# A change to a kernel

A Trainium2 kernel in Tile for eight cores. Each change is traced through the code before it is run; then its result is given, and at the end why.

## The inputs

From the reference program:

~~~python
kernel_name = 'mk_flamingo_gated_d1_seqx_r8_4a287d'
~~~

The reference program's inputs, by name, type and shape, before any split over the cores:

~~~text
x: bfloat16 [8, 128, 256]
ctx_2048: bfloat16 [8, 128, 256]
g_xattn: bfloat16 [1]
g_ffn: bfloat16 [1]
L0_xattn_ssm_kernel: bfloat16 [16, 256]
L0_xattn_D: bfloat16 [16]
L0_ffn_gating_w: bfloat16 [256, 8]
L0_ffn_w1: bfloat16 [8, 256, 1024]
L0_ffn_b1: bfloat16 [8, 1024]
L0_ffn_w2: bfloat16 [8, 1024, 256]
L0_ffn_b2: bfloat16 [8, 256]
~~~

## The kernel

This version passes the check below.

~~~python
import numpy as np
import ml_dtypes
from concourse import mybir
import concourse.bass as bass
BF = mybir.dt.bfloat16
F16 = mybir.dt.float16
F32 = mybir.dt.float32
U32 = mybir.dt.uint32
ALU = mybir.AluOpType
ACT = mybir.ActivationFunctionType
ALL = ("core_a", "core_b", "hbm")
CAP = 320
NT = 384
def input_shard_spec():
    return {
        "x": (None, ALL, None),
        "ctx_2048": (None, ALL, None),
        "L0_xattn_ssm_kernel": (ALL, None),
        "L0_xattn_D": (ALL,),
        "L0_ffn_w1": (ALL, None, None),
        "L0_ffn_b1": (ALL, None),
        "L0_ffn_w2": (ALL, None, None),
        "L0_ffn_b2": (ALL, None),
    }
def _consts():
    p = np.arange(128)
    return -(p[:, None] >= p[None, :]).astype(np.float32).astype(ml_dtypes.bfloat16)
def _consts16():
    iota = np.broadcast_to(np.arange(NT, dtype=np.float32), (128, NT))
    eye = np.eye(128, dtype=np.float32)
    return np.concatenate([eye, iota], axis=1).astype(np.float16)
def _consts32():
    p = np.arange(128, dtype=np.float32)
    last = np.where(p < CAP - 256, p + 257, 5000.0).astype(np.float32)
    cols = [p + 1, p + 129, last] + [np.full(128, i, np.float32) for i in range(8)]
    return np.stack(cols, axis=1).astype(np.float32)
def kernel(tc, ins, outs):
    with tc.manual_schedule():
        _body(tc, ins, outs)
def _body(tc, ins, outs):
    nc = tc.nc
    x, ctx = ins["x"], ins["ctx_2048"]
    kern, Dp = ins["L0_xattn_ssm_kernel"], ins["L0_xattn_D"]
    gw, w1, b1, w2, b2 = (ins["L0_ffn_" + k] for k in ("gating_w", "w1", "b1", "w2", "b2"))
    g1, g2 = ins["g_xattn"], ins["g_ffn"]
    out = outs[0]
    G = [list(range(8))]
    V, S, P, PE, SP = nc.vector, nc.scalar, nc.gpsimd, nc.tensor, nc.sync
    cbf = nc.inline_tensor(_consts(), name="cbf")
    c16 = nc.inline_tensor(_consts16(), name="c16")
    c32 = nc.inline_tensor(_consts32(), name="c32")
    with tc.sbuf_pool(name="sb", bufs=1) as sb, tc.psum_pool(name="ps", bufs=1) as ps:
        def st(shape, dt, name):
            return sb.tile(shape, dt, name=name)
        def pw(shape, dt, name):
            return ps.tile(shape, dt, name=name, tag="w", bufs=4)
        xs, cs = st([128, 256], BF, "xs"), st([128, 256], BF, "cs")
        ds = st([128, 2], BF, "ds")
        DI = st([128, 2, 128], BF, "DI")
        gs = st([128, 2], BF, "gs")
        K = st([128, 128], BF, "K")
        K16 = st([128, 128 + NT], F16, "K16")
        K32 = st([128, 11], F32, "K32")
        Wg = st([128, 2, 8], F16, "Wg")
        T = st([128, 768], BF, "T")
        kp = st([1, 2, 384], BF, "kp")
        gt = st([128, 2, 8], BF, "gt")
        W1 = st([128, 2, 1024], BF, "W1")
        W1c = st([128, 2, 1024], BF, "W1c")
        cmb = st([128, 1024], BF, "cmb")
        TD = st([128, 2, 128], BF, "TD")
        W2 = st([128, 8, 256], BF, "W2")
        b1r = st([8, 128], BF, "b1r")
        b2b = st([128, 256], BF, "b2b")
        ones = st([128, 128], BF, "ones")
        I = st([128, 128], BF, "I")
        eps = st([128, 1], F32, "eps")
        mean1 = st([128, 128], BF, "mean1")
        hT = st([128, 8, NT], BF, "hT")
        dum = ps.tile([128, 512], F32, name="dum", tag="dum")
        x2 = [ps.tile([128, 128], F32, name=f"x2{k}", tag=f"x2{k}") for k in range(2)]
        lg = ps.tile([128, 8], F32, name="lg", tag="lg")
        wm = st([128, 512], BF, "wm")
        def warm(n, cols=512):
            for _ in range(n):
                PE.matmul(dum[:, 0:cols], wm[:, 0:128], wm[:, 0:cols], start=True, stop=True)
        V.memset(wm[:], 0.0)
        V.memset(kp[:, :, 0:128], 0.0)
        V.memset(ones[:], 1.0)
        SP.dma_start(out=kp[0:1, :, 128:384], in_=kern[:, :].rearrange("(o h) l -> o h l", o=1))
        SP.dma_start(out=xs[:], in_=x[:, :, :].rearrange("b c l -> c b l"))
        SP.dma_start(out=cs[:], in_=ctx[:, :, :].rearrange("b c l -> c b l"))
        kps = kp[0:1, :, :]
        src = bass.AP(tensor=kps.tensor, offset=kps.offset + 128, ap=[list(kps.ap[0]), [-1, 128], [1, 640]])
        SP.dma_start(out=T[:, 0:640], in_=src)
        SP.dma_start(out=K32[:], in_=c32[:, :])
        SP.dma_start(out=K[:], in_=cbf[:, :])
        SP.dma_start(out=W1[:], in_=w1[0, :, :].rearrange("(k p) h -> p k h", p=128))
        SP.dma_start(out=K16[:], in_=c16[:, :])
        SP.dma_start(out=W2[:], in_=w2[0, :, :].rearrange("(k p) d -> p k d", p=128))
        SP.dma_start(out=b1r[:], in_=b1[0, :].rearrange("(k p) -> k p", p=128))
        SP.dma_start(out=b2b[:], in_=b2[0:1, :].broadcast_to([128, 256]))
        S.preload_act_table_set("natural_log_exp_and_others")
        P.dma_start(out=gs[:, 0:1], in_=g1[:].rearrange("(o h) -> o h", o=1).broadcast_to([128, 1]))
        P.dma_start(out=ds[:], in_=Dp[:].rearrange("(o h) -> o h", o=1).broadcast_to([128, 2]))
        P.affine_select(I[:], ones[:], pattern=[[-1, 128]], compare_op=ALU.is_equal, fill=0.0, base=0, channel_multiplier=1)
        P.dma_start(out=gt[:], in_=gw[:, :].rearrange("(k p) e -> p k e", p=128))
        P.dma_start(out=gs[:, 1:2], in_=g2[:].rearrange("(o h) -> o h", o=1).broadcast_to([128, 1]))
        V.memset(eps[:], 1e-5)
        V.memset(mean1[:], -1.0 / 256.0)
        gf = st([128, 2], F32, "gf")
        tg = st([128, 2], F32, "tg")
        def gate_a(k):
            c = slice(k, k + 1)
            V.tensor_scalar(gf[:, c], gs[:, c], 30.0, 2.0, ALU.min, ALU.mult)
            S.activation(gf[:, c], gf[:, c], ACT.Exp)
        def gate_b(k):
            c = slice(k, k + 1)
            V.tensor_scalar(gf[:, c], gf[:, c], 1.0, None, ALU.add)
            V.reciprocal(gf[:, c], gf[:, c])
            V.tensor_scalar(tg[:, c], gf[:, c], -2.0, 1.0, ALU.mult, ALU.add)
        bst = st([128, 6], F32, "bst")
        mv = st([128, 2], F32, "mv")
        rs = st([128, 1], F32, "rs")
        q = st([128, 256], BF, "q")
        cT = st([128, 2, 128], BF, "cT")
        xT = st([128, 2, 128], BF, "xT")
        qT = st([128, 2, 128], BF, "qT")
        def transposes(src_t):
            pt = pw([128, 2, 128], BF, "pt")
            for k in range(2):
                PE.transpose(pt[:, k, :], src_t[:, k * 128 : (k + 1) * 128], I[:])
            return pt
        warm(7)
        V.bn_stats(bst[:], xs[:])
        gate_a(0)
        V.bn_aggr(mv[:], bst[:])
        S.activation(rs[:], mv[:, 1:2], ACT.Ln, bias=eps[:])
        S.activation(rs[:], rs[:], ACT.Exp, scale=-0.5)
        gate_b(0)
        P.tensor_tensor(
            DI[:], I[:].unsqueeze(1).broadcast_to([128, 2, 128]), ds[:].unsqueeze(2).broadcast_to([128, 2, 128]), ALU.mult
        )
        ptc = transposes(cs)
        S.copy(cT[:], ptc[:])
        kv = [[st([128, 8, 8, 8], BF, f"kv{m}{h}") for h in range(2)] for m in range(2)]
        cTv = cT[:].rearrange("p m (h i b) -> p m h i b", h=2, b=8)
        def mkkv(m, h, eng):
            a = cTv[:, m, h].unsqueeze(2).broadcast_to([128, 8, 8, 8])
            bq = cTv[:, m, h].unsqueeze(1).broadcast_to([128, 8, 8, 8])
            eng.tensor_tensor(kv[m][h][:], a, bq, ALU.mult)
        mkkv(0, 0, V)
        V.tensor_tensor(rs[:], rs[:], tg[:, 0:1], ALU.mult)
        V.tensor_scalar(q[:], xs[:], mv[:, 0:1], rs[:], ALU.subtract, ALU.mult)
        mkkv(1, 1, P)
        mkkv(0, 1, V)
        mkkv(1, 0, V)
        TA = T[:].rearrange("p (h w) -> p h w", h=2)[:, :, 0:128]
        P.tensor_tensor(TD[:], TA, DI[:], ALU.add)
        cm = pw([128, 8], F32, "cm")
        PE.matmul(cm[:], mean1[:], gt[:, 0, :], start=True, stop=False)
        PE.matmul(cm[:], mean1[:], gt[:, 1, :], start=False, stop=True)
        ptx = transposes(xs)
        ncs = st([128, 8], F32, "ncs")
        S.copy(ncs[:], cm[:])
        S.copy(xT[:], ptx[:])
        warm(1)
        ptq = transposes(q)
        P.tensor_tensor(Wg[:], gt[:], ncs[:].unsqueeze(1).broadcast_to([128, 2, 8]), ALU.add)
        S.copy(qT[:], ptq[:])
        qTv = qT[:].rearrange("p m (h i b) -> p m h i b", h=2, b=8)
        Pm = [st([128, 8, 2, 8, 8], BF, f"Pm{l}") for l in range(2)]
        ysb = [[st([128, 8, 8, 8], BF, f"ysb{l}{h}") for h in range(2)] for l in range(2)]
        def kvf(m, h):
            return kv[m][h][:].rearrange("p i j b -> p (i j b)")
        def conv(l, h):
            y = pw([128, 8, 8, 8], F32, "y")
            yf = y[:].rearrange("p i j b -> p (i j b)")
            if l == 0:
                PE.matmul(yf, DI[:, h, :], kvf(0, h), start=True, stop=False)
                PE.matmul(yf, TA[:, h, :], kvf(0, h), start=False, stop=True)
            else:
                PE.matmul(yf, T[:, 384 * h + 128 : 384 * h + 256], kvf(0, h), start=True, stop=False)
                PE.matmul(yf, TD[:, h, :], kvf(1, h), start=False, stop=True)
            return y
        def qmul(l, h, y, act):
            src = y
            if act:
                S.copy(ysb[l][h][:], y[:])
                src = ysb[l][h]
            qq = qTv[:, l, h].unsqueeze(2).broadcast_to([128, 8, 8, 8])
            V.tensor_tensor(Pm[l][:, :, h], src[:], qq, ALU.mult)
        y00 = conv(0, 0)
        y01 = conv(0, 1)
        y10 = conv(1, 0)
        y11 = conv(1, 1)
        qmul(0, 0, y00, False)
        qmul(0, 1, y01, True)
        xb = st([128, 256], BF, "xb")
        def lhs(l, i):
            return Pm[l][:, i].rearrange("p h j b -> p (h j b)")
        def project(l):
            for i in range(8):
                PE.matmul(lg[:], lhs(l, i), Wg[:, l, :], start=False, stop=(l == 1 and i == 7))
            for i in range(8):
                PE.matmul(x2[l][:], lhs(l, i), I[:], start=False, stop=(i == 7))
        for l in range(2):
            PE.matmul(x2[l][:], xT[:, l, :], I[:], start=True, stop=False)
            PE.matmul(lg[:], xT[:, l, :], Wg[:, l, :], start=(l == 0), stop=False)
        qmul(1, 0, y10, True)
        project(0)
        S.copy(ysb[1][1][:], y11[:])
        S.copy(xb[:, 0:128], x2[0][:])
        V.tensor_tensor(Pm[1][:, :, 1], ysb[1][1][:], qTv[:, 1, 1].unsqueeze(2).broadcast_to([128, 8, 8, 8]), ALU.mult)
        project(1)
        cw = []
        for k in range(2):
            c = pw([128, 512], F32, "cw")
            for j in range(2):
                PE.matmul(c[:], mean1[:], W1[:, j, k * 512 : k * 512 + 512], start=(j == 0), stop=(j == 1))
            cw.append(c)
        warm(1)
        bst2 = st([128, 2, 6], F32, "bst2")
        mv2 = st([128, 2], F32, "mv2")
        rs2 = st([128, 1], F32, "rs2")
        mx = st([128, 8], F32, "mx")
        ix = st([128, 8], U32, "ix")
        eq = st([128, 8, 2], BF, "eq")
        mk = st([128, 8], F32, "mk")
        nr = st([128, 8, 1], F32, "nr")
        io8 = K32[:, 3:11]
        P.memset(hT[:, :, CAP:NT], 0.0)
        V.bn_stats(bst2[:, 0, :], xb[:, 0:128])
        V.max(mx[:], lg[:])
        S.copy(xb[:, 128:256], x2[1][:])
        V.max_index(ix[:], mx[:], lg[:])
        V.tensor_tensor(
            eq[:],
            io8.unsqueeze(2).broadcast_to([128, 8, 2]),
            ix[:, 0:2].unsqueeze(1).broadcast_to([128, 8, 2]),
            ALU.is_equal,
        )
        V.bn_stats(bst2[:, 1, :], xb[:, 128:256])
        V.tensor_tensor(mk[:], eq[:, :, 0], eq[:, :, 1], ALU.add)
        V.bn_aggr(mv2[:], bst2[:])
        S.activation(rs2[:], mv2[:, 1:2], ACT.Ln, bias=eps[:])
        S.activation(rs2[:], rs2[:], ACT.Exp, scale=-0.5)
        S.copy(cmb[:, 0:512], cw[0][:])
        S.copy(cmb[:, 512:1024], cw[1][:])
        def center(c, eng):
            cc_ = slice(256 * c, 256 * c + 256)
            eng.tensor_tensor(W1c[:, :, cc_], W1[:, :, cc_], cmb[:, cc_].unsqueeze(1).broadcast_to([128, 2, 256]), ALU.add)
        nb = st([128, 1], F32, "nb")
        E = st([128, 8], F32, "E")
        Sm = st([128, 1], F32, "Sm")
        E2 = st([128, 8], F32, "E2")
        den = st([128, 1], F32, "den")
        wt = st([128, 8, 1], F32, "wt")
        def weights():
            yield V.tensor_tensor(E2[:], E[:], mk[:], ALU.mult)
            yield V.reduce_sum(den[:], E2[:], axis=mybir.AxisListType.X)
            yield V.scalar_tensor_tensor(den[:], Sm[:], 1e-8, den[:], ALU.mult, ALU.add)
            yield V.reciprocal(den[:], den[:])
            yield V.tensor_scalar(wt[:, :, 0], E2[:], den[:], tg[:, 1:2], ALU.mult, ALU.mult)
        mr = st([128, 8, 2], BF, "mr")
        xr = st([128, 8, 256], BF, "xr")
        nrr = st([128, 8, 1], F32, "nrr")
        wr = st([128, 8, 1], F32, "wr")
        sd = [st([128, 8, 128], BF, f"sd{k}") for k in range(2)]
        rv = [st([128, 8, 128], BF, f"rv{k}") for k in range(2)]
        fa = [st([128, 4, 256], BF, f"fa{k}") for k in range(2)]
        fo = [st([128, 128], BF, f"fo{k}") for k in range(2)]
        xo = [st([128, 1, 128], BF, f"xo{k}") for k in range(2)]
        outs_all = [mr[:], xr[:], nrr[:], wr[:], rv[0][:], rv[1][:], fa[0][:], fa[1][:]]
        with tc.collective(replica_groups=G, shared_outs=outs_all, sems=9) as cc:
            a2a, ag = "R p S f -> S p R f", "R p f -> S p R f"
            tok = "R (c b) S f -> S (R c) b f"
            def send(k, dst, src, **kw):
                return cc.remote_dma_broadcast_einops(dst[:], src[:], remote_sem=cc.sems[k], **kw)
            def sendf(k, dst, src, **kw):
                d = dst[:].rearrange("p r (h f) -> p (r h) f", h=2)
                return cc.remote_dma_broadcast_einops(d, src[:], remote_sem=cc.sems[k], **kw)
            def recv(k, dst, n):
                cc.wait_inc(cc.sems[k], n, acquire=[dst[:]])
            xrv = xr[:].rearrange("p b (h f) -> p h b f", h=2)
            def sendx(h):
                return cc.remote_dma_broadcast_einops(
                    xrv[:, h], xb[:, h * 128 : h * 128 + 128], remote_sem=cc.sems[1 + 3 * h], repeat="R (c b) f -> S (R c) b f", sizes={"b": 8}
                )
            n1 = sendx(0)
            n0 = send(0, mr, eq, rearrange=tok, sizes={"b": 8})
            n4 = sendx(1)
            recv(0, mr, n0)
            I16, IO = K16[:, 0:128], K16[:, 128 : 128 + NT]
            incb = st([128, 8], BF, "incb")
            pe16 = st([128, 8], F16, "pe16")
            pos = st([128, 8], F32, "pos")
            ms = st([128, 8], F32, "ms")
            b1T = st([128, 8], F32, "b1T")
            posB = st([128, 1024], F16, "posB")
            pp = pw([128, 8], F32, "pp")
            V.tensor_tensor_scan(incb[:], mr[:, :, 0], mr[:, :, 1], 0.0, ALU.add, ALU.add)
            for k in range(2):
                PE.matmul(pp[:], K[:], mr[:, :, k], start=(k == 0), stop=False)
            PE.matmul(pp[:], ones[:], incb[:], start=False, stop=True)
            V.tensor_tensor(ms[:], mr[:, :, 0], mr[:, :, 1], ALU.add)
            V.tensor_copy(pos[:], pp[:])
            V.scalar_tensor_tensor(pe16[:], pos[:], 1.0, ms[:], ALU.add, ALU.mult)
            V.tensor_scalar(nr[:, :, 0], mk[:], rs2[:], None, ALU.mult)
            V.tensor_scalar(nb[:], mx[:, 0:1], rs2[:], -1.0, ALU.mult, ALU.mult)
            n2 = send(2, nrr, nr, rearrange=tok, sizes={"b": 8})
            gate_a(1)
            b1p = pw([128, 8], BF, "b1p")
            PE.transpose(b1p[:], b1r[:], I[0:8, 0:8])
            V.tensor_copy(b1T[:], b1p[:])
            center(0, V)
            center(1, V)
            center(3, P)
            for hh in range(2):
                pr = pw([128, 512], F32, "pr")
                for r in range(4):
                    rr = hh * 4 + r
                    PE.matmul(pr[:, r * 128 : (r + 1) * 128], pe16[:, rr : rr + 1].broadcast_to([128, 128]), I16, start=True, stop=True)
                if hh == 0:
                    S.activation(E[:], lg[:], ACT.Exp, bias=nb[:], scale=rs2[:], accum_out=Sm[:])
                S.copy(posB[:, hh * 512 : hh * 512 + 512], pr[:])
            gate_b(1)
            warm(2)
            for h, n in enumerate((n1, n4)):
                cc.wait_inc(cc.sems[1 + 3 * h], n, acquire=[xrv[:, h]])
            recv(2, nrr, n2)
            wid = [min(CAP, 128 * b + 128) for b in range(8)]
            Dt = [st([128, wid[b]], BF, f"D{b}") for b in range(8)]
            pb = [pw([128, CAP], F32, f"pb{k}") for k in range(2)]
            wsteps = weights()
            order = [7, 6, 5, 4, 3, 2, 0, 1]
            for j, b in enumerate(order):
                V.tensor_scalar(Dt[b][:], IO[:, 0 : wid[b]], pos[:, b : b + 1], nrr[:, b, :], ALU.is_equal, ALU.mult)
                if j >= 2:
                    next(wsteps, None)
                if j == 5:
                    center(2, V)
            def disp(j, k):
                b = order[j]
                PE.matmul(
                    pb[k][:, 0 : wid[b]], xr[:, b, k * 128 : (k + 1) * 128], Dt[b][:], start=(j == 0), stop=(j == 7)
                )
            for j in range(6):
                for k in range(2):
                    disp(j, k)
            for k in range(2):
                disp(6, k)
                disp(7, k)
            n3 = send(3, wr, wt, rearrange=tok, sizes={"b": 8})
            recv(3, wr, n3)
            bT = st([128, 2, CAP], BF, "bT")
            V.tensor_copy(bT[:, 0, :], pb[0][:])
            S.copy(bT[:, 1, :], pb[1][:])
            pid = P.partition_id()
            xr16 = xr[:].rearrange("p b (h f) -> p (b h) f", h=2)
            for k in range(2):
                P.tensor_copy(xo[k][:], xr16[:, bass.ds(pid + 8 * k, 1), :])
            CT = st([128, 3, 1024], BF, "CT")
            for m in range(8):
                hp = pw([128, CAP], F32, "hp")
                for k in range(2):
                    PE.matmul(hp[:], W1c[:, k, m * 128 : (m + 1) * 128], bT[:, k, :], start=(k == 0), stop=(k == 1))
                if m % 2 == 0:
                    S.activation(hT[:, m, 0:CAP], hp[:], ACT.Relu, bias=b1T[:, m : m + 1])
                else:
                    V.tensor_scalar(hT[:, m, 0:CAP], hp[:], b1T[:, m : m + 1], 0.0, ALU.add, ALU.max)
            for k in range(3):
                V.tensor_scalar(CT[:, k, :], posB[:], K32[:, k : k + 1], None, ALU.is_equal)
            oe = st([128, 3, 256], BF, "oe")
            for s in range(3):
                op = pw([128, 256], F32, "op")
                for m in range(8):
                    PE.matmul(op[:], hT[:, m, s * 128 : (s + 1) * 128], W2[:, m, :], start=(m == 0), stop=(m == 7))
                V.tensor_tensor(oe[:, s, :], op[:], b2b[:], ALU.add)
            cps = {}
            def comb(b, ss):
                last = min(2, b)
                if b not in cps:
                    cps[b] = pw([128, 256], F32, "cp")
                cp = cps[b]
                for s in ss:
                    if s <= last:
                        PE.matmul(cp[:], CT[:, s, b * 128 : (b + 1) * 128], oe[:, s, :], start=(s == 0), stop=(s == last))
                if ss[-1] == 2:
                    o = sd[b // 4][:, 2 * (b % 4) : 2 * (b % 4) + 2, :]
                    i = cp[:].rearrange("p (h f) -> p h f", h=2)
                    if b % 2 == 0:
                        S.mul(o, i, wr[:, b, :])
                    else:
                        V.tensor_scalar(o, i, wr[:, b, :], None, ALU.mult)
            def total(d):
                fp = pw([128, 128], F32, "fp")
                for r in range(8):
                    PE.matmul(fp[:], I[:], rv[d][:, r, :], start=(r == 0), stop=(r == 7))
                V.tensor_tensor(fo[d][:], fp[:], xo[d][:, 0, :], ALU.add)
            comb(0, [0, 1, 2])
            comb(1, [0, 1, 2])
            comb(2, [0, 1, 2])
            comb(3, [0, 1, 2])
            n5 = send(5, rv[0], sd[0], rearrange=a2a)
            recv(5, rv[0], n5)
            for r in range(4, 8):
                comb(r, [0, 1, 2])
            n6 = send(6, rv[1], sd[1], rearrange=a2a)
            recv(6, rv[1], n6)
            total(0)
            n7 = sendf(7, fa[0], fo[0], repeat=ag)
            recv(7, fa[0], n7)
            total(1)
            n8 = sendf(8, fa[1], fo[1], repeat=ag)
            recv(8, fa[1], n8)
            for d in range(2):
                (S, SP)[d].dma_start(out=out[4 * d : 4 * d + 4, :, :].rearrange("b p l -> p b l"), in_=fa[d][:])
~~~

## The check

Each version is built for the chip and then run in the instruction-level simulator with its race detector on. The run must end, and the outputs must be finite and agree with the reference within bounds. A version can fail by a data race, a semaphore race, a deadlock, NaN or inf, wrong values, a read of memory that it has not written, or a refusal by the build. The simulator fills memory that was never written with NaN and refuses most reads of bytes that still belong to an earlier tile. Tile gives a tile its slot at its first write; tiles of one tag take their slots in the order in which the code first writes them, while other ready work may be reordered; a deadlock over slots is found when the kernel is built.

## Change 1, to the kernel above

~~~diff
--- before.py
+++ after.py
@@ -1,3 +1,4 @@
+from contextlib import ExitStack
 import numpy as np
 import ml_dtypes
 from concourse import mybir
@@ -49,11 +50,15 @@
     cbf = nc.inline_tensor(_consts(), name="cbf")
     c16 = nc.inline_tensor(_consts16(), name="c16")
     c32 = nc.inline_tensor(_consts32(), name="c32")
-    with tc.sbuf_pool(name="sb", bufs=1) as sb, tc.psum_pool(name="ps", bufs=1) as ps:
+    with ExitStack() as es:
+        sb = es.enter_context(tc.sbuf_pool(name="sb", bufs=1))
+        ps = es.enter_context(tc.psum_pool(name="ps", bufs=1))
         def st(shape, dt, name):
             return sb.tile(shape, dt, name=name)
         def pw(shape, dt, name):
             return ps.tile(shape, dt, name=name, tag="w", bufs=4)
+        def pz(shape, dt, name, tag):
+            return pw(shape, dt, name) if tag == "w" else ps.tile(shape, dt, name=name, tag=tag)
         xs, cs = st([128, 256], BF, "xs"), st([128, 256], BF, "cs")
         ds = st([128, 2], BF, "ds")
         DI = st([128, 2, 128], BF, "DI")
@@ -62,7 +67,9 @@
         K16 = st([128, 128 + NT], F16, "K16")
         K32 = st([128, 11], F32, "K32")
         Wg = st([128, 2, 8], F16, "Wg")
-        T = st([128, 768], BF, "T")
+        T = st([128, 2, 256], BF, "T")
+        tgI = st([128, 128], F16, "tgI")
+        Wgt = st([128, 2, 8], F16, "Wgt")
         kp = st([1, 2, 384], BF, "kp")
         gt = st([128, 2, 8], BF, "gt")
         W1 = st([128, 2, 1024], BF, "W1")
@@ -76,7 +83,7 @@
         I = st([128, 128], BF, "I")
         eps = st([128, 1], F32, "eps")
         mean1 = st([128, 128], BF, "mean1")
-        hT = st([128, 8, NT], BF, "hT")
+        hT = st([128, 8, CAP], BF, "hT")
         dum = ps.tile([128, 512], F32, name="dum", tag="dum")
         x2 = [ps.tile([128, 128], F32, name=f"x2{k}", tag=f"x2{k}") for k in range(2)]
         lg = ps.tile([128, 8], F32, name="lg", tag="lg")
@@ -87,12 +94,15 @@
         V.memset(wm[:], 0.0)
         V.memset(kp[:, :, 0:128], 0.0)
         V.memset(ones[:], 1.0)
+        S.dma_start(out=cs[:], in_=ctx[:, :, :].rearrange("b c l -> (b c) l"))
+        S.preload_act_table_set("natural_log_exp_and_others")
+        S.dma_start(out=gt[:], in_=gw[:, :].rearrange("(k p) e -> p k e", p=128))
         SP.dma_start(out=kp[0:1, :, 128:384], in_=kern[:, :].rearrange("(o h) l -> o h l", o=1))
-        SP.dma_start(out=xs[:], in_=x[:, :, :].rearrange("b c l -> c b l"))
-        SP.dma_start(out=cs[:], in_=ctx[:, :, :].rearrange("b c l -> c b l"))
+        SP.dma_start(out=xs[:], in_=x[:, :, :].rearrange("b c l -> (b c) l"))
         kps = kp[0:1, :, :]
-        src = bass.AP(tensor=kps.tensor, offset=kps.offset + 128, ap=[list(kps.ap[0]), [-1, 128], [1, 640]])
-        SP.dma_start(out=T[:, 0:640], in_=src)
+        for h in range(2):
+            src = bass.AP(tensor=kps.tensor, offset=kps.offset + 128 + 384 * h, ap=[list(kps.ap[0]), [-1, 128], [1, 256]])
+            (SP, S)[h].dma_start(out=T[:, h, :], in_=src)
         SP.dma_start(out=K32[:], in_=c32[:, :])
         SP.dma_start(out=K[:], in_=cbf[:, :])
         SP.dma_start(out=W1[:], in_=w1[0, :, :].rearrange("(k p) h -> p k h", p=128))
@@ -100,25 +110,17 @@
         SP.dma_start(out=W2[:], in_=w2[0, :, :].rearrange("(k p) d -> p k d", p=128))
         SP.dma_start(out=b1r[:], in_=b1[0, :].rearrange("(k p) -> k p", p=128))
         SP.dma_start(out=b2b[:], in_=b2[0:1, :].broadcast_to([128, 256]))
-        S.preload_act_table_set("natural_log_exp_and_others")
         P.dma_start(out=gs[:, 0:1], in_=g1[:].rearrange("(o h) -> o h", o=1).broadcast_to([128, 1]))
         P.dma_start(out=ds[:], in_=Dp[:].rearrange("(o h) -> o h", o=1).broadcast_to([128, 2]))
         P.affine_select(I[:], ones[:], pattern=[[-1, 128]], compare_op=ALU.is_equal, fill=0.0, base=0, channel_multiplier=1)
-        P.dma_start(out=gt[:], in_=gw[:, :].rearrange("(k p) e -> p k e", p=128))
         P.dma_start(out=gs[:, 1:2], in_=g2[:].rearrange("(o h) -> o h", o=1).broadcast_to([128, 1]))
         V.memset(eps[:], 1e-5)
         V.memset(mean1[:], -1.0 / 256.0)
         gf = st([128, 2], F32, "gf")
         tg = st([128, 2], F32, "tg")
-        def gate_a(k):
-            c = slice(k, k + 1)
-            V.tensor_scalar(gf[:, c], gs[:, c], 30.0, 2.0, ALU.min, ALU.mult)
-            S.activation(gf[:, c], gf[:, c], ACT.Exp)
-        def gate_b(k):
-            c = slice(k, k + 1)
-            V.tensor_scalar(gf[:, c], gf[:, c], 1.0, None, ALU.add)
-            V.reciprocal(gf[:, c], gf[:, c])
-            V.tensor_scalar(tg[:, c], gf[:, c], -2.0, 1.0, ALU.mult, ALU.add)
+        m2 = st([128, 2], F32, "m2")
+        P.memset(m2[:], -2.0)
+        oT = st([128, 2, 128], BF, "oT")
         bst = st([128, 6], F32, "bst")
         mv = st([128, 2], F32, "mv")
         rs = st([128, 1], F32, "rs")
@@ -131,18 +133,34 @@
             for k in range(2):
                 PE.transpose(pt[:, k, :], src_t[:, k * 128 : (k + 1) * 128], I[:])
             return pt
-        warm(7)
+        warm(4)
         V.bn_stats(bst[:], xs[:])
-        gate_a(0)
         V.bn_aggr(mv[:], bst[:])
-        S.activation(rs[:], mv[:, 1:2], ACT.Ln, bias=eps[:])
-        S.activation(rs[:], rs[:], ACT.Exp, scale=-0.5)
-        gate_b(0)
         P.tensor_tensor(
             DI[:], I[:].unsqueeze(1).broadcast_to([128, 2, 128]), ds[:].unsqueeze(2).broadcast_to([128, 2, 128]), ALU.mult
         )
-        ptc = transposes(cs)
-        S.copy(cT[:], ptc[:])
+        mr = st([128, 8, 2], BF, "mr")
+        xr = st([128, 8, 256], BF, "xr")
+        nrr = st([128, 8, 1], F32, "nrr")
+        wr = st([128, 8, 1], F32, "wr")
+        PIECES = [(6, 2), (4, 2), (2, 2), (0, 2)]
+        NP = len(PIECES)
+        sd = [st([128, 8, 32 * n], BF, f"sd{k}") for k, (_, n) in enumerate(PIECES)]
+        rv = [st([128, 8, 32 * n], BF, f"rv{k}") for k, (_, n) in enumerate(PIECES)]
+        fa = [st([128, n, 256], BF, f"fa{k}") for k, (_, n) in enumerate(PIECES)]
+        fo = [st([128, 32 * n], BF, f"fo{k}") for k, (_, n) in enumerate(PIECES)]
+        xo = [st([128, 32 * n], BF, f"xo{k}") for k, (_, n) in enumerate(PIECES)]
+        outs_all = [mr[:], xr[:], nrr[:], wr[:]] + [t[:] for t in rv + fa]
+        cc = es.enter_context(tc.collective(replica_groups=G, shared_outs=outs_all, sems=5 + 2 * NP))
+        def unmix(dst, pt):
+            S.copy(dst[:].rearrange("p m (c b) -> p m c b", b=8), pt[:].rearrange("p m (b c) -> p m c b", b=8))
+        unmix(cT, transposes(cs))
+        S.activation(rs[:], mv[:, 1:2], ACT.Ln, bias=eps[:])
+        S.activation(rs[:], rs[:], ACT.Exp, scale=-0.5)
+        warm(2)
+        ptx = transposes(xs)
+        warm(2)
+        unmix(xT, ptx)
         kv = [[st([128, 8, 8, 8], BF, f"kv{m}{h}") for h in range(2)] for m in range(2)]
         cTv = cT[:].rearrange("p m (h i b) -> p m h i b", h=2, b=8)
         def mkkv(m, h, eng):
@@ -150,24 +168,16 @@
             bq = cTv[:, m, h].unsqueeze(1).broadcast_to([128, 8, 8, 8])
             eng.tensor_tensor(kv[m][h][:], a, bq, ALU.mult)
         mkkv(0, 0, V)
-        V.tensor_tensor(rs[:], rs[:], tg[:, 0:1], ALU.mult)
+        mkkv(0, 1, V)
+        mkkv(1, 1, P)
         V.tensor_scalar(q[:], xs[:], mv[:, 0:1], rs[:], ALU.subtract, ALU.mult)
-        mkkv(1, 1, P)
-        mkkv(0, 1, V)
+        ptq = transposes(q)
+        unmix(qT, ptq)
+        V.tensor_tensor(TD[:, 0, :], T[:, 0, 0:128], DI[:, 0, :], ALU.add)
+        V.tensor_tensor(TD[:, 1, :], T[:, 1, 0:128], DI[:, 1, :], ALU.add)
         mkkv(1, 0, V)
-        TA = T[:].rearrange("p (h w) -> p h w", h=2)[:, :, 0:128]
-        P.tensor_tensor(TD[:], TA, DI[:], ALU.add)
-        cm = pw([128, 8], F32, "cm")
-        PE.matmul(cm[:], mean1[:], gt[:, 0, :], start=True, stop=False)
-        PE.matmul(cm[:], mean1[:], gt[:, 1, :], start=False, stop=True)
-        ptx = transposes(xs)
-        ncs = st([128, 8], F32, "ncs")
-        S.copy(ncs[:], cm[:])
-        S.copy(xT[:], ptx[:])
-        warm(1)
-        ptq = transposes(q)
-        P.tensor_tensor(Wg[:], gt[:], ncs[:].unsqueeze(1).broadcast_to([128, 2, 8]), ALU.add)
-        S.copy(qT[:], ptq[:])
+        P.tensor_scalar(gf[:], gs[:], 30.0, 2.0, ALU.min, ALU.mult)
+        S.activation(gf[:], gf[:], ACT.Exp)
         qTv = qT[:].rearrange("p m (h i b) -> p m h i b", h=2, b=8)
         Pm = [st([128, 8, 2, 8, 8], BF, f"Pm{l}") for l in range(2)]
         ysb = [[st([128, 8, 8, 8], BF, f"ysb{l}{h}") for h in range(2)] for l in range(2)]
@@ -176,12 +186,9 @@
         def conv(l, h):
             y = pw([128, 8, 8, 8], F32, "y")
             yf = y[:].rearrange("p i j b -> p (i j b)")
-            if l == 0:
-                PE.matmul(yf, DI[:, h, :], kvf(0, h), start=True, stop=False)
-                PE.matmul(yf, TA[:, h, :], kvf(0, h), start=False, stop=True)
-            else:
-                PE.matmul(yf, T[:, 384 * h + 128 : 384 * h + 256], kvf(0, h), start=True, stop=False)
-                PE.matmul(yf, TD[:, h, :], kvf(1, h), start=False, stop=True)
+            if l == 1:
+                PE.matmul(yf, T[:, h, 128:256], kvf(0, h), start=True, stop=False)
+            PE.matmul(yf, TD[:, h, :], kvf(l, h), start=(l == 0), stop=True)
             return y
         def qmul(l, h, y, act):
             src = y
@@ -192,26 +199,38 @@
             V.tensor_tensor(Pm[l][:, :, h], src[:], qq, ALU.mult)
         y00 = conv(0, 0)
         y01 = conv(0, 1)
+        cm = ps.tile([128, 8], F32, name="cm", tag="dum")
+        PE.matmul(cm[:], mean1[:], gt[:, 0, :], start=True, stop=False)
+        PE.matmul(cm[:], mean1[:], gt[:, 1, :], start=False, stop=True)
+        ncs = st([128, 8], F32, "ncs")
+        y11 = conv(1, 1)
         y10 = conv(1, 0)
-        y11 = conv(1, 1)
+        P.tensor_scalar(gf[:], gf[:], 1.0, None, ALU.add)
+        P.tensor_tensor(gf[:], m2[:], gf[:], ALU.divide)
+        P.tensor_scalar(tg[:], gf[:], 1.0, None, ALU.add)
         qmul(0, 0, y00, False)
-        qmul(0, 1, y01, True)
+        S.copy(ysb[0][1][:], y01[:])
+        S.copy(ncs[:], cm[:])
+        qmul(0, 1, ysb[0][1], False)
+        P.tensor_tensor(Wg[:], gt[:], ncs[:].unsqueeze(1).broadcast_to([128, 2, 8]), ALU.add)
+        P.tensor_scalar(tgI[:], I[:], tg[:, 0:1], None, ALU.mult)
+        P.tensor_tensor(Wgt[:], Wg[:], tg[:, 0:1].unsqueeze(2).broadcast_to([128, 2, 8]), ALU.mult)
+        P.memset(oT[:, :, 64:128], 0.0)
+        qmul(1, 1, y11, True)
         xb = st([128, 256], BF, "xb")
         def lhs(l, i):
             return Pm[l][:, i].rearrange("p h j b -> p (h j b)")
         def project(l):
             for i in range(8):
-                PE.matmul(lg[:], lhs(l, i), Wg[:, l, :], start=False, stop=(l == 1 and i == 7))
+                PE.matmul(lg[:], lhs(l, i), Wgt[:, l, :], start=False, stop=(l == 1 and i == 7))
             for i in range(8):
-                PE.matmul(x2[l][:], lhs(l, i), I[:], start=False, stop=(i == 7))
+                PE.matmul(x2[l][:], lhs(l, i), tgI[:], start=False, stop=(i == 7))
         for l in range(2):
             PE.matmul(x2[l][:], xT[:, l, :], I[:], start=True, stop=False)
             PE.matmul(lg[:], xT[:, l, :], Wg[:, l, :], start=(l == 0), stop=False)
         qmul(1, 0, y10, True)
         project(0)
-        S.copy(ysb[1][1][:], y11[:])
         S.copy(xb[:, 0:128], x2[0][:])
-        V.tensor_tensor(Pm[1][:, :, 1], ysb[1][1][:], qTv[:, 1, 1].unsqueeze(2).broadcast_to([128, 8, 8, 8]), ALU.mult)
         project(1)
         cw = []
         for k in range(2):
@@ -219,7 +238,7 @@
             for j in range(2):
                 PE.matmul(c[:], mean1[:], W1[:, j, k * 512 : k * 512 + 512], start=(j == 0), stop=(j == 1))
             cw.append(c)
-        warm(1)
+        warm(4)
         bst2 = st([128, 2, 6], F32, "bst2")
         mv2 = st([128, 2], F32, "mv2")
         rs2 = st([128, 1], F32, "rs2")
@@ -229,11 +248,11 @@
         mk = st([128, 8], F32, "mk")
         nr = st([128, 8, 1], F32, "nr")
         io8 = K32[:, 3:11]
-        P.memset(hT[:, :, CAP:NT], 0.0)
+        oe = st([128, 3, 256], BF, "oe")
         V.bn_stats(bst2[:, 0, :], xb[:, 0:128])
         V.max(mx[:], lg[:])
+        V.max_index(ix[:], mx[:], lg[:])
         S.copy(xb[:, 128:256], x2[1][:])
-        V.max_index(ix[:], mx[:], lg[:])
         V.tensor_tensor(
             eq[:],
             io8.unsqueeze(2).broadcast_to([128, 8, 2]),
@@ -241,8 +260,8 @@
             ALU.is_equal,
         )
         V.bn_stats(bst2[:, 1, :], xb[:, 128:256])
+        V.bn_aggr(mv2[:], bst2[:])
         V.tensor_tensor(mk[:], eq[:, :, 0], eq[:, :, 1], ALU.add)
-        V.bn_aggr(mv2[:], bst2[:])
         S.activation(rs2[:], mv2[:, 1:2], ACT.Ln, bias=eps[:])
         S.activation(rs2[:], rs2[:], ACT.Exp, scale=-0.5)
         S.copy(cmb[:, 0:512], cw[0][:])
@@ -262,157 +281,185 @@
             yield V.scalar_tensor_tensor(den[:], Sm[:], 1e-8, den[:], ALU.mult, ALU.add)
             yield V.reciprocal(den[:], den[:])
             yield V.tensor_scalar(wt[:, :, 0], E2[:], den[:], tg[:, 1:2], ALU.mult, ALU.mult)
-        mr = st([128, 8, 2], BF, "mr")
-        xr = st([128, 8, 256], BF, "xr")
-        nrr = st([128, 8, 1], F32, "nrr")
-        wr = st([128, 8, 1], F32, "wr")
-        sd = [st([128, 8, 128], BF, f"sd{k}") for k in range(2)]
-        rv = [st([128, 8, 128], BF, f"rv{k}") for k in range(2)]
-        fa = [st([128, 4, 256], BF, f"fa{k}") for k in range(2)]
-        fo = [st([128, 128], BF, f"fo{k}") for k in range(2)]
-        xo = [st([128, 1, 128], BF, f"xo{k}") for k in range(2)]
-        outs_all = [mr[:], xr[:], nrr[:], wr[:], rv[0][:], rv[1][:], fa[0][:], fa[1][:]]
-        with tc.collective(replica_groups=G, shared_outs=outs_all, sems=9) as cc:
-            a2a, ag = "R p S f -> S p R f", "R p f -> S p R f"
-            tok = "R (c b) S f -> S (R c) b f"
-            def send(k, dst, src, **kw):
-                return cc.remote_dma_broadcast_einops(dst[:], src[:], remote_sem=cc.sems[k], **kw)
-            def sendf(k, dst, src, **kw):
-                d = dst[:].rearrange("p r (h f) -> p (r h) f", h=2)
-                return cc.remote_dma_broadcast_einops(d, src[:], remote_sem=cc.sems[k], **kw)
-            def recv(k, dst, n):
-                cc.wait_inc(cc.sems[k], n, acquire=[dst[:]])
-            xrv = xr[:].rearrange("p b (h f) -> p h b f", h=2)
-            def sendx(h):
-                return cc.remote_dma_broadcast_einops(
-                    xrv[:, h], xb[:, h * 128 : h * 128 + 128], remote_sem=cc.sems[1 + 3 * h], repeat="R (c b) f -> S (R c) b f", sizes={"b": 8}
-                )
-            n1 = sendx(0)
-            n0 = send(0, mr, eq, rearrange=tok, sizes={"b": 8})
-            n4 = sendx(1)
-            recv(0, mr, n0)
-            I16, IO = K16[:, 0:128], K16[:, 128 : 128 + NT]
-            incb = st([128, 8], BF, "incb")
-            pe16 = st([128, 8], F16, "pe16")
-            pos = st([128, 8], F32, "pos")
-            ms = st([128, 8], F32, "ms")
-            b1T = st([128, 8], F32, "b1T")
-            posB = st([128, 1024], F16, "posB")
-            pp = pw([128, 8], F32, "pp")
-            V.tensor_tensor_scan(incb[:], mr[:, :, 0], mr[:, :, 1], 0.0, ALU.add, ALU.add)
+        a2a, ag = "R p S f -> S p R f", "R p f -> S p R f"
+        tok = "R (c b) S f -> S (R c) b f"
+        def send(k, dst, src, **kw):
+            return cc.remote_dma_broadcast_einops(dst[:], src[:], remote_sem=cc.sems[k], **kw)
+        def sendf(k, dst, src, **kw):
+            d = dst[:].rearrange("p b l -> p (b l)").rearrange("p (s f) -> p s f", s=8)
+            return cc.remote_dma_broadcast_einops(d, src[:], remote_sem=cc.sems[k], **kw)
+        def recv(k, dst, n):
+            cc.wait_inc(cc.sems[k], n, acquire=[dst[:]])
+        xrv = xr[:].rearrange("p b (h f) -> p h b f", h=2)
+        def sendx(h):
+            return cc.remote_dma_broadcast_einops(
+                xrv[:, h], xb[:, h * 128 : h * 128 + 128], remote_sem=cc.sems[1 + 3 * h], repeat="R (c b) f -> S (R c) b f", sizes={"b": 8}
+            )
+        n1 = sendx(0)
+        n4 = sendx(1)
+        n0 = send(0, mr, eq, rearrange=tok, sizes={"b": 8})
+        recv(0, mr, n0)
+        I16, IO = K16[:, 0:128], K16[:, 128 : 128 + NT]
+        incb = st([128, 8], BF, "incb")
+        pe16 = st([128, 8], F16, "pe16")
+        pos = st([128, 8], F32, "pos")
+        ms = st([128, 8], F32, "ms")
+        b1T = st([128, 8], F32, "b1T")
+        posB = st([128, 1024], F16, "posB")
+        pp = pw([128, 8], F32, "pp")
+        V.tensor_scalar(nr[:, :, 0], mk[:], rs2[:], None, ALU.mult)
+        V.tensor_scalar(nb[:], mx[:, 0:1], rs2[:], -1.0, ALU.mult, ALU.mult)
+        V.tensor_tensor_scan(incb[:], mr[:, :, 0], mr[:, :, 1], 0.0, ALU.add, ALU.add)
+        for k in range(2):
+            PE.matmul(pp[:], K[:], mr[:, :, k], start=(k == 0), stop=False)
+        PE.matmul(pp[:], ones[:], incb[:], start=False, stop=True)
+        b1p = pw([128, 8], BF, "b1p")
+        PE.transpose(b1p[:], b1r[:], I[0:8, 0:8])
+        warm(2)
+        V.tensor_tensor(ms[:], mr[:, :, 0], mr[:, :, 1], ALU.add)
+        V.tensor_copy(pos[:], pp[:])
+        V.scalar_tensor_tensor(pe16[:], pos[:], 1.0, ms[:], ALU.add, ALU.mult)
+        n2 = send(2, nrr, nr, rearrange=tok, sizes={"b": 8})
+        for c in (1, 2, 3):
+            center(c, P)
+        S.activation(E[:], lg[:], ACT.Exp, bias=nb[:], scale=rs2[:], accum_out=Sm[:])
+        for h, n in enumerate((n1, n4)):
+            cc.wait_inc(cc.sems[1 + 3 * h], n, acquire=[xrv[:, h]])
+        recv(2, nrr, n2)
+        wid = [min(CAP, 128 * b + 128) for b in range(8)]
+        Dt = [st([128, wid[b]], BF, f"D{b}") for b in range(8)]
+        pb = [pw([128, CAP], F32, f"pb{k}") for k in range(2)]
+        wsteps = weights()
+        order = [7, 6, 5, 4, 3, 2, 0, 1]
+        for j, b in enumerate(order):
+            V.tensor_scalar(Dt[b][:], IO[:, 0 : wid[b]], pos[:, b : b + 1], nrr[:, b, :], ALU.is_equal, ALU.mult)
+        V.tensor_copy(b1T[:], b1p[:])
+        center(0, V)
+        def disp(j, k):
+            b = order[j]
+            PE.matmul(
+                pb[k][:, 0 : wid[b]], xr[:, b, k * 128 : (k + 1) * 128], Dt[b][:], start=(j == 0), stop=(j == 7)
+            )
+        for j in range(6):
             for k in range(2):
-                PE.matmul(pp[:], K[:], mr[:, :, k], start=(k == 0), stop=False)
-            PE.matmul(pp[:], ones[:], incb[:], start=False, stop=True)
-            V.tensor_tensor(ms[:], mr[:, :, 0], mr[:, :, 1], ALU.add)
-            V.tensor_copy(pos[:], pp[:])
-            V.scalar_tensor_tensor(pe16[:], pos[:], 1.0, ms[:], ALU.add, ALU.mult)
-            V.tensor_scalar(nr[:, :, 0], mk[:], rs2[:], None, ALU.mult)
-            V.tensor_scalar(nb[:], mx[:, 0:1], rs2[:], -1.0, ALU.mult, ALU.mult)
-            n2 = send(2, nrr, nr, rearrange=tok, sizes={"b": 8})
-            gate_a(1)
-            b1p = pw([128, 8], BF, "b1p")
-            PE.transpose(b1p[:], b1r[:], I[0:8, 0:8])
-            V.tensor_copy(b1T[:], b1p[:])
-            center(0, V)
-            center(1, V)
-            center(3, P)
-            for hh in range(2):
-                pr = pw([128, 512], F32, "pr")
-                for r in range(4):
-                    rr = hh * 4 + r
-                    PE.matmul(pr[:, r * 128 : (r + 1) * 128], pe16[:, rr : rr + 1].broadcast_to([128, 128]), I16, start=True, stop=True)
-                if hh == 0:
-                    S.activation(E[:], lg[:], ACT.Exp, bias=nb[:], scale=rs2[:], accum_out=Sm[:])
-                S.copy(posB[:, hh * 512 : hh * 512 + 512], pr[:])
-            gate_b(1)
-            warm(2)
-            for h, n in enumerate((n1, n4)):
-                cc.wait_inc(cc.sems[1 + 3 * h], n, acquire=[xrv[:, h]])
-            recv(2, nrr, n2)
-            wid = [min(CAP, 128 * b + 128) for b in range(8)]
-            Dt = [st([128, wid[b]], BF, f"D{b}") for b in range(8)]
-            pb = [pw([128, CAP], F32, f"pb{k}") for k in range(2)]
-            wsteps = weights()
-            order = [7, 6, 5, 4, 3, 2, 0, 1]
-            for j, b in enumerate(order):
-                V.tensor_scalar(Dt[b][:], IO[:, 0 : wid[b]], pos[:, b : b + 1], nrr[:, b, :], ALU.is_equal, ALU.mult)
-                if j >= 2:
-                    next(wsteps, None)
-                if j == 5:
-                    center(2, V)
-            def disp(j, k):
-                b = order[j]
-                PE.matmul(
-                    pb[k][:, 0 : wid[b]], xr[:, b, k * 128 : (k + 1) * 128], Dt[b][:], start=(j == 0), stop=(j == 7)
-                )
-            for j in range(6):
-                for k in range(2):
-                    disp(j, k)
-            for k in range(2):
-                disp(6, k)
-                disp(7, k)
-            n3 = send(3, wr, wt, rearrange=tok, sizes={"b": 8})
-            recv(3, wr, n3)
-            bT = st([128, 2, CAP], BF, "bT")
-            V.tensor_copy(bT[:, 0, :], pb[0][:])
-            S.copy(bT[:, 1, :], pb[1][:])
-            pid = P.partition_id()
-            xr16 = xr[:].rearrange("p b (h f) -> p (b h) f", h=2)
-            for k in range(2):
-                P.tensor_copy(xo[k][:], xr16[:, bass.ds(pid + 8 * k, 1), :])
-            CT = st([128, 3, 1024], BF, "CT")
+                disp(j, k)
+        for k in range(2):
+            disp(6, k)
+            disp(7, k)
+        bT = st([128, 2, CAP], BF, "bT")
+        V.tensor_copy(bT[:, 0, :], pb[0][:])
+        S.copy(bT[:, 1, :], pb[1][:])
+        pid = P.partition_id()
+        xrf = xr[:].rearrange("p b l -> p (b l)")
+        for k, (b0, n) in enumerate(PIECES):
+            P.tensor_copy(xo[k][:], xrf[:, bass.ds(pid * (32 * n) + b0 * 256, 32 * n)])
+        CT = st([128, 3, 1024], BF, "CT")
+        b2T = st([128, 2], F32, "b2T")
+        b2p = pz([128, 2], F32, "b2p", "dum")
+        for k in range(2):
+            PE.matmul(b2p[:, k : k + 1], b2b[0:1, k * 128 : k * 128 + 128], ones[0:1, 0:1], start=True, stop=True)
+        S.copy(b2T[:], b2p[:])
+        prs = []
+        for hh in range(2):
+            pr = pz([128, 512], F32, "pr", ("lg", "x20")[hh])
+            for r in range(4):
+                rr = hh * 4 + r
+                PE.matmul(pr[:, r * 128 : (r + 1) * 128], pe16[:, rr : rr + 1].broadcast_to([128, 128]), I16, start=True, stop=True)
+            prs.append(pr)
+            P.tensor_copy(posB[:, hh * 512 : hh * 512 + 512], pr[:])
+        hps = {}
+        def ffn1(m, k):
+            if m not in hps:
+                hps[m] = pz([128, CAP], F32, "hp", ("x21", "w", "w", "w", "w", "dum", "x21", "w")[m])
+            PE.matmul(hps[m][:], W1c[:, k, m * 128 : (m + 1) * 128], bT[:, k, :], start=(k == 0), stop=(k == 1))
+        def relu(m):
+            if m % 2 == 0:
+                S.activation(hT[:, m, :], hps[m][:], ACT.Relu, bias=b1T[:, m : m + 1])
+            else:
+                V.tensor_scalar(hT[:, m, :], hps[m][:], b1T[:, m : m + 1], 0.0, ALU.add, ALU.max)
+        ffn1(0, 0)
+        ffn1(1, 0)
+        ffn1(0, 1)
+        relu(0)
+        ffn1(1, 1)
+        relu(1)
+        next(wsteps, None)
+        next(wsteps, None)
+        for m in range(2, 8):
+            ffn1(m, 0)
+            ffn1(m, 1)
+            relu(m)
+            if m % 2:
+                next(wsteps, None)
+        n3 = send(3, wr, wt, rearrange=tok, sizes={"b": 8})
+        recv(3, wr, n3)
+        for k in (0, 2, 1):
+            V.tensor_scalar(CT[:, k, 128 * k :], posB[:, 128 * k :], K32[:, k : k + 1], None, ALU.is_equal)
+        def ffn2(s, ms=range(8), op=None):
+            if op is None:
+                op = pz([128, 256], F32, "op", ("w", "dum")[s])
+            for m in ms:
+                PE.matmul(op[:], hT[:, m, s * 128 : (s + 1) * 128], W2[:, m, :], start=(m == 0), stop=(m == 7))
+            if ms[-1] == 7:
+                V.tensor_tensor(oe[:, s, :], op[:], b2b[:], ALU.add)
+            return op
+        ffn2(0)
+        for d in range(2):
+            opT = pz([128, 64], F32, "opT", "w")
             for m in range(8):
-                hp = pw([128, CAP], F32, "hp")
-                for k in range(2):
-                    PE.matmul(hp[:], W1c[:, k, m * 128 : (m + 1) * 128], bT[:, k, :], start=(k == 0), stop=(k == 1))
-                if m % 2 == 0:
-                    S.activation(hT[:, m, 0:CAP], hp[:], ACT.Relu, bias=b1T[:, m : m + 1])
-                else:
-                    V.tensor_scalar(hT[:, m, 0:CAP], hp[:], b1T[:, m : m + 1], 0.0, ALU.add, ALU.max)
-            for k in range(3):
-                V.tensor_scalar(CT[:, k, :], posB[:], K32[:, k : k + 1], None, ALU.is_equal)
-            oe = st([128, 3, 256], BF, "oe")
-            for s in range(3):
-                op = pw([128, 256], F32, "op")
-                for m in range(8):
-                    PE.matmul(op[:], hT[:, m, s * 128 : (s + 1) * 128], W2[:, m, :], start=(m == 0), stop=(m == 7))
-                V.tensor_tensor(oe[:, s, :], op[:], b2b[:], ALU.add)
-            cps = {}
-            def comb(b, ss):
-                last = min(2, b)
-                if b not in cps:
-                    cps[b] = pw([128, 256], F32, "cp")
-                cp = cps[b]
-                for s in ss:
-                    if s <= last:
-                        PE.matmul(cp[:], CT[:, s, b * 128 : (b + 1) * 128], oe[:, s, :], start=(s == 0), stop=(s == last))
-                if ss[-1] == 2:
-                    o = sd[b // 4][:, 2 * (b % 4) : 2 * (b % 4) + 2, :]
-                    i = cp[:].rearrange("p (h f) -> p h f", h=2)
-                    if b % 2 == 0:
-                        S.mul(o, i, wr[:, b, :])
-                    else:
-                        V.tensor_scalar(o, i, wr[:, b, :], None, ALU.mult)
-            def total(d):
-                fp = pw([128, 128], F32, "fp")
-                for r in range(8):
-                    PE.matmul(fp[:], I[:], rv[d][:, r, :], start=(r == 0), stop=(r == 7))
-                V.tensor_tensor(fo[d][:], fp[:], xo[d][:, 0, :], ALU.add)
-            comb(0, [0, 1, 2])
-            comb(1, [0, 1, 2])
-            comb(2, [0, 1, 2])
-            comb(3, [0, 1, 2])
-            n5 = send(5, rv[0], sd[0], rearrange=a2a)
-            recv(5, rv[0], n5)
-            for r in range(4, 8):
-                comb(r, [0, 1, 2])
-            n6 = send(6, rv[1], sd[1], rearrange=a2a)
-            recv(6, rv[1], n6)
-            total(0)
-            n7 = sendf(7, fa[0], fo[0], repeat=ag)
-            recv(7, fa[0], n7)
-            total(1)
-            n8 = sendf(8, fa[1], fo[1], repeat=ag)
-            recv(8, fa[1], n8)
-            for d in range(2):
-                (S, SP)[d].dma_start(out=out[4 * d : 4 * d + 4, :, :].rearrange("b p l -> p b l"), in_=fa[d][:])
+                PE.matmul(opT[:], W2[:, m, d * 128 : d * 128 + 128], hT[:, m, 256:320], start=(m == 0), stop=(m == 7))
+            S.activation(oT[:, d, 0:64], opT[:], ACT.Identity, bias=b2T[:, d : d + 1])
+        oq = pz([128, 2, 128], BF, "oq", "lg")
+        op1 = ffn2(1, range(0, 5))
+        for d in range(2):
+            PE.transpose(oq[:, d, :], oT[:, d, :], I[:])
+        ffn2(1, range(5, 8), op1)
+        S.copy(oe[:, 2, :], oq[:].rearrange("p d f -> p (d f)"))
+        cps = {}
+        def comb(b, ss):
+            use = [s for s in (0, 2, 1) if s <= b]
+            if b not in cps:
+                cps[b] = pz([128, 256], F32, "cp", ("w", "w", "w", "w", "w", "w", "x21", "x20")[b])
+            for s in ss:
+                if s in use:
+                    PE.matmul(
+                        cps[b][:], CT[:, s, b * 128 : (b + 1) * 128], oe[:, s, :], start=(s == use[0]), stop=(s == use[-1])
+                    )
+        def scale(b):
+            k = [i for i, (b0, n) in enumerate(PIECES) if b0 <= b < b0 + n][0]
+            j = (b - PIECES[k][0]) * 256
+            o = sd[k][:].rearrange("p s f -> p (s f)")[:, j : j + 256]
+            if b % 2 == 0:
+                S.mul(o, cps[b][:], wr[:, b, :])
+            else:
+                V.tensor_scalar(o, cps[b][:], wr[:, b, :], None, ALU.mult)
+        def total(k):
+            fp = pz([128, 32 * PIECES[k][1]], F32, "fp", ("dum", "lg", "x20", "x21")[k])
+            for r in range(8):
+                PE.matmul(fp[:], I[:], rv[k][:, r, :], start=(r == 0), stop=(r == 7))
+            V.tensor_tensor(fo[k][:], fp[:], xo[k][:], ALU.add)
+        def out_piece(k):
+            total(k)
+            n = sendf(5 + NP + k, fa[k], fo[k], repeat=ag)
+            recv(5 + NP + k, fa[k], n)
+        def give(k):
+            n = send(5 + k, rv[k], sd[k], rearrange=a2a)
+            recv(5 + k, rv[k], n)
+        head = (7, 6, 5, 4)
+        for ss in ([0], [2]):
+            for b in head:
+                comb(b, ss)
+        for b in head:
+            comb(b, [1])
+            scale(b)
+            if b % 2 == 0:
+                give((7 - b) // 2)
+        for b in (3, 2, 1, 0):
+            comb(b, [0, 2, 1])
+            scale(b)
+            if b % 2 == 0:
+                give((7 - b) // 2)
+        for k in range(NP):
+            out_piece(k)
+        for k, (b0, n) in enumerate(PIECES):
+            SP.dma_start(out=out[b0 : b0 + n, :, :].rearrange("b p l -> p b l"), in_=fa[k][:])
~~~

### Trace

1. Hunks in order.
- Pools and the collective enter through an `ExitStack`; `pz` is added, which calls `ps.tile` for any tag and `pw` for "w".
- `T` becomes [128, 2, 256]; `tgI` and `Wgt` are new; `hT` shrinks to `CAP` columns.
- `cs`, `gt` and half of `T` load from the ACT queue; `xs` and `cs` load as "(b c) l".
- `gate_a` and `gate_b` go; `m2` and `oT` arrive, and the gate is computed on `P`, but for its `Exp` on `S`.
- Receive tiles move up; four `PIECES`; `sems=5 + 2 * NP`.
- `unmix` copies, `TD` on `V`, `conv` uses `TD` in both halves, `cm` takes tag "dum".
- `project` uses `Wgt` and `tgI`.
- The body is flattened; `posB` is copied by `P`; `hp`, `op`, `opT`, `oq`, `cp` and `fp` take mixed PSUM tags; the third expert block is computed transposed.
- The return is sent in four pieces.

2. Loads. With 16 local channels per core, `x` as "(b c) l" puts channel c of batch b on partition 16b+c, where the old load used 8c+b. `unmix` views the transpose column as "(b c)" and writes "(c b)", so `cT`, `xT` and `qT` get back the order that "p m (h i b)" expects. `q` is normalised per row, which holds in either row order. Closed.

3. `T`. The old source offset 128 with 384 columns per half gave `T[p, 384h+j] = kp[128 + 384h + j - p]`. The new two DMAs start at 128+384h and give the same for j below 256. The smallest index in a half is 128-127 = 1 and the largest is 128+255 = 383, inside the 384 columns. `conv` reads `T[:, h, 128:256]` and `TD` is built from `T[:, h, 0:128]`, so all bytes are written. The sum `DI` + `TA` in one matmul replaces two accumulated ones for l=0. Closed.

4. Gate. `gf` is exp(2·min(g,30)), then +1, then -2 divided by it, then +1, which is tanh. `m2`, `gs` and `gf` are all in SBUF, so `P` may read them. `tgI` and `Wgt` scale the product terms by `tg[:, 0:1]`, replacing the removed `rs` multiply, while the residual matmuls keep `I` and `Wg`. Closed on values.

5. The slot of "dum". The tile `dum` is made with tag "dum" in the pool of `bufs=1`, and `warm` still writes `dum[:, 0:cols]`; the diff leaves that function as it was. Early `warm(4)`, `warm(2)`, `warm(2)` give `dum` the slot. Then `cm = ps.tile([128, 8], F32, name="cm", tag="dum")` is written by PE. After that come `warm(4)` behind `cw` and `warm(2)` behind the `b1p` transpose, both still on the old tile. Can `cm` get the slot? With one slot, `cm` needs the release of `dum`, which depends on every accessor, including the six later warm matmuls. These stand behind `cm` on the same PE queue under `manual_schedule`. That reads as a slot cycle. How manual scheduling treats a tile written again after a later tile of its tag is not printed, so this is a strong suspicion, kept open.

6. Semaphores. `NP` is 4, so there are 13: 0 to 4 for mr, x halves, nrr and wr, 5 to 8 for `rv`, 9 to 12 for `fa`. `give((7 - b) // 2)` at b=6, 4, 2, 0 gives 0, 1, 2, 3, each index once. `out_piece` uses 9 to 12 once. No semaphore is shared. Closed.

7. Weights. `weights()` yields five steps: two `next` after `relu(1)`, then m=3, 5, 7, making five. `wt` is written before `send(3, ...)`. `E` and `Sm` come from the `S.activation` over `lg` before. Closed.

8. `posB`. The new lines are `pr = pz([128, 512], F32, "pr", ("lg", "x20")[hh])`, and `pz` with a tag other than "w" returns `ps.tile(...)`. `ps` is `tc.psum_pool`. PE matmuls fill `pr`, as PSUM output must be. Then `P.tensor_copy(posB[:, hh * 512 : hh * 512 + 512], pr[:])` runs, with `P` = `nc.gpsimd` from `V, S, P, PE, SP = ...`. Is this operand legal? The Trainium skill's page "PSUM — Partial Sum Buffer" states that GpSimd has no PSUM read or write port and that a GpSimd op with a PSUM operand fails the back end's verifier. The engine is named explicitly, so nothing can reroute it. The old line was `S.copy(posB[...], pr[:])`, on an engine that can read PSUM. Both trips, hh=0 (tag "lg") and hh=1 (tag "x20"), are illegal. This does not depend on a schedule.

9. Other `P` work. `xo` copies read `xrf`, in SBUF; with n=2 the slice is `pid*64 + b0*256`, up to 448+1536+64 = 2048, the row's end. `center` reads `W1` and `cmb`, in SBUF. `Wg` reads `ncs`, the SBUF copy of `cm`. Only step 8 gives `P` a PSUM operand.

10. `hT` and the third block. `ffn2` is called for s=0 and 1, columns up to 256; `opT` reads 256:320, inside `CAP`. `oT[:, :, 64:128]` is zeroed by `P.memset`, so the transposes read written bytes, and `oe[:, 2, :]` is finite in all 128 rows. Bias: `b2T` is `b2b` turned onto partitions by a K=1 matmul. Closed.

11. `CT` and `comb`. `CT[:, k, 128 * k :]` skips columns that `comb` never reads, since `use` holds only s ≤ b. For b=7, s runs 0, 2, 1 with start at 0 and stop at 1; for b=0 only s=0, with start and stop together. `scale` places block b at offset 0 or 256 of a 512-wide piece, and `sendf` lays `fa` out as eight parts of 64, matching. Closed.

12. Late tags. `lg` is read last by the `E` activation before `pr` takes its slot; `oq` follows `pr`. `b2p`, `hp` 5, `op` 1 and `fp` 0 follow one another in "dum". `x21` carries x2[1], `hp` 0, `hp` 6, `cp` 6 and `fp` 3 in sequence; `x20` carries x2[0], `pr`, `cp` 7 and `fp` 2. Each earlier reader precedes the next writer in code order, so only `cm` against `dum` is odd.

13. Weighing. Two faults stand. The GpSimd read of PSUM is certain from the printed lines and is a property of the instruction itself. The "dum" slot cycle would also be found at build, but rests on how the scheduler treats the reopened tile. If the operand check stands where the instruction is recorded, it comes before slots are assigned on leaving the context; if only in the verifier afterwards, the deadlock could come first. The illegal operand ranks first, and the forecast is that the build refuses the kernel at the `posB` copy on `P`.

Verdict before the run: the build refuses it (chance of passing: 3 in 100).

### Result

The version was refused by the build.

~~~text
AssertionError: tensor_tensor on nc.gpsimd: divide with in0 dt.float32, in1 dt.float32 and out dt.float32 has no Pool-engine datapath: with a floating-point out the Pool engine runs only pow, or add, subtract and mult on floating-point inputs (neuron-cc: NCC_IBIR766 "the Pool engine only supports pow/add/subtract/mult for float TensorTensor", or NCC_IXCG966 / NCC_IXCG083 when in0 is a 32- or 64-bit integer); use nc.vector.tensor_tensor
~~~

## Trying a fix

The message names a float32 `divide` by `tensor_tensor` on `nc.gpsimd`. The change brings it in with `P.tensor_tensor(gf[:], m2[:], gf[:], ALU.divide)`; `m2` and `gf` are F32. Pool float TensorTensor has only pow, add, subtract and mult, so the divide cannot stay on Pool; the message names the Vector engine. It is the only divide. Two faults of the trace stand behind it. Step 8: `P.tensor_copy` reads `pr` in PSUM, so both copies go back to `S.copy`. Step 5: `cm` needs the single slot of `dum`, whose later warm matmuls follow `cm` on PE. Taking a fresh tile of tag "dum" in each `warm` call ends every hold before `cm`, which keeps its tag; tag "w" would shift the slots of `y`.

~~~diff
--- before.py
+++ after.py
@@ -85,9 +85,9 @@
         mean1 = st([128, 128], BF, "mean1")
         hT = st([128, 8, CAP], BF, "hT")
-        dum = ps.tile([128, 512], F32, name="dum", tag="dum")
         x2 = [ps.tile([128, 128], F32, name=f"x2{k}", tag=f"x2{k}") for k in range(2)]
         lg = ps.tile([128, 8], F32, name="lg", tag="lg")
         wm = st([128, 512], BF, "wm")
         def warm(n, cols=512):
+            dum = ps.tile([128, 512], F32, name="dum", tag="dum")
             for _ in range(n):
                 PE.matmul(dum[:, 0:cols], wm[:, 0:128], wm[:, 0:cols], start=True, stop=True)
@@ -207,5 +207,5 @@
         y10 = conv(1, 0)
         P.tensor_scalar(gf[:], gf[:], 1.0, None, ALU.add)
-        P.tensor_tensor(gf[:], m2[:], gf[:], ALU.divide)
+        V.tensor_tensor(gf[:], m2[:], gf[:], ALU.divide)
         P.tensor_scalar(tg[:], gf[:], 1.0, None, ALU.add)
         qmul(0, 0, y00, False)
@@ -367,5 +367,5 @@
                 PE.matmul(pr[:, r * 128 : (r + 1) * 128], pe16[:, rr : rr + 1].broadcast_to([128, 128]), I16, start=True, stop=True)
             prs.append(pr)
-            P.tensor_copy(posB[:, hh * 512 : hh * 512 + 512], pr[:])
+            S.copy(posB[:, hh * 512 : hh * 512 + 512], pr[:])
         hps = {}
         def ffn1(m, k):
~~~

The divide moves to the engine that the message names, and no Pool instruction touches PSUM any more. Each `warm` tile ends with its own matmuls, so `cm` waits only for earlier ones, and `warm(4)` waits only for `S.copy(ncs[:], cm[:])`, which needs no later PE work. PSUM stays at eight slots. The risks are another refused Pool form, the early collective scope and the mixed tags, none of which has been run yet. Chance of passing: 72 in 100.

The patched version stopped with an error in the simulator.

~~~text
concourse.bass_interp.WorkerFailure: Worker process crashed during simulation: 1 (exit code 1), 2 (exit code 1), 3 (exit code 1), 4 (exit code 1), 5 (exit code 1), 6 (exit code 1), 7 (exit code 1), 8 (exit code 1)
Worker 1 raised NotImplementedError: DVE TensorTensor wait:S[Pool_88]>=6 out=[dt.float32@gf_155_set:[[2, 128], [1, 2]]] in=[dt.float32@m2_157_set:[[2, 128], [1, 2]], dt.float32@gf_155_set:[[2, 128], [1, 2]]] op=AluOpType.divide  update:S[DVE_88]++1 layer=timed_kernel: divide has no VectorE implementation on trn2 (neuron-cc rejects it); use GpSimd
(The other workers' errors are in this exception's `raised`, and on stderr.)
~~~

### A second try, on top of the first

The run shows that the first cause was right about Pool but the patch fell short: the build now passes, so no slot deadlock and no refused PSUM read remain, but the quotient went to an engine that lacks it too. The message names a DVE TensorTensor with `gf` as output, `m2` and `gf` as float32 inputs and op divide: `divide has no VectorE implementation on trn2`. That is the patched line `V.tensor_tensor(gf[:], m2[:], gf[:], ALU.divide)`. Its advice to use GpSimd meets the first message's refusal of float divide there. The gate needs -2 / (exp + 1), so the repair must build it without divide: `V.reciprocal`, which the kernel used for the same `gf` before the change, then a Pool mult by `m2`, which holds -2.0.

~~~diff
--- before.py
+++ after.py
@@ -207,5 +207,6 @@
         y10 = conv(1, 0)
         P.tensor_scalar(gf[:], gf[:], 1.0, None, ALU.add)
-        V.tensor_tensor(gf[:], m2[:], gf[:], ALU.divide)
+        V.reciprocal(gf[:], gf[:])
+        P.tensor_tensor(gf[:], m2[:], gf[:], ALU.mult)
         P.tensor_scalar(tg[:], gf[:], 1.0, None, ALU.add)
         qmul(0, 0, y00, False)
~~~

The reciprocal of exp + 1, times -2, plus 1 is the same tanh, and Pool mult on floats is in the first message's allowed list. Tile orders the two engines over `gf`; the reciprocal waits on nothing behind it in the Vector queue. The simulator stopped early in the kernel, so values, races and the later exchanges are still untested; the trace closes most of them. Chance of passing: 80 in 100.

The patched version passed the check.

The build accepts the patched version and every simulated check passes; it was not run on a chip. The patch cures the fault. It gives up part of the move to Pool: the reciprocal runs on Vector and both `posB` copies on ScalarE, while the -2 product stays on Pool. The hunks for `posB` and for `warm` were never run alone, so the passing run does not prove that either was needed.

## Why change 1 failed

The Pool rule comes from the first message: with a floating-point output, a `tensor_tensor` there runs only pow, or add, subtract and mult on floating-point inputs. The run of the first try adds a second rule: VectorE has no divide on trn2 either, so moving the instruction is no cure. Before the change `gate_b` took `V.reciprocal` and then multiplied by -2.0, so neither engine was asked to divide.

On a chip. The build refuses this version, so no program exists and nothing reaches a chip.

The trace in hindsight. The outcome was right, but by a wrong cause: step 8 decided it on the PSUM read by `P.tensor_copy`, while the build stopped earlier, at the divide. Step 4 quotes that operation, "then -2 divided by it", and checks only memory and value, not whether Pool has divide. Its "so `P` may read them" is true but does not make the instruction legal. Step 9's "Only step 8 gives `P` a PSUM operand" holds on recount. Step 13's "the build refuses the kernel at the `posB` copy on `P`" is false, and its count "Two faults stand" leaves out the divide. The patched version has neither step 8's PSUM read nor step 5's reopened tile, so the runs test neither; step 8's rule still rests on the page of the Trainium skill that it names. Step 5 rested on unprinted scheduler behaviour, as it says itself.

To carry over. When a change moves elementwise arithmetic to another engine, check the ALU operation against what that engine runs for that dtype, as well as the memory of its operands: a float `tensor_tensor` divide is refused on Pool and has no VectorE implementation on trn2, while a reciprocal on VectorE and a mult on Pool pass.
